# DLRM tower: whole-tile stores of the pairwise products, sample-blocked pair loads, and a new order for the late turn, multiply and output steps

A Trainium2 kernel in raw Bass, reviewed for correctness before it was run.

## The reference

~~~python
import numpy as np
import jax
import jax.numpy as jnp
def _softmax(x, axis=-1):
    return jax.nn.softmax(x, axis=axis)
def _gelu(x):
    return jax.nn.gelu(x, approximate=True)
def _silu(x):
    return jax.nn.silu(x)
def _sigmoid(x):
    return jax.nn.sigmoid(x)
def _layernorm(x, axis=-1, eps=1e-05):
    m = jnp.mean(x, axis=axis, keepdims=True)
    v = jnp.var(x, axis=axis, keepdims=True)
    return (x - m) / jnp.sqrt(v + eps)
def _scatter_add(tgt, idx, src, axis=0):
    return tgt.at[idx].add(src)
def _segment_sum(src, seg, n):
    return jax.ops.segment_sum(src, seg, n)
kernel_name = 'mk_dlrm_tower_d1_rec_r8_aaf8be'
def setup_inputs(seed: int=0):
    np.random.seed(seed)
    _w = jnp.asarray
    def _rec_inputs():
        import jax
        import jax.numpy as jnp
        _tk = jax.random.key(seed)
        ids = jnp.stack([jax.random.randint(jax.random.fold_in(_tk, 200 + f), (512,), 0, v, jnp.int32) for f, v in enumerate([1000, 1250, 125000, 12500, 12500, 1000, 1000, 12500, 12500, 1250, 12500, 1250, 12500, 1250, 1250, 1250, 1000, 1000, 1250, 1250, 12500, 1000, 1250, 1250, 12500, 1250])], axis=1)
        tbl_0 = 0.05 * jax.random.normal(jax.random.fold_in(_tk, 500 + 0), (1000, 128), jnp.float32)
        tbl_1 = 0.05 * jax.random.normal(jax.random.fold_in(_tk, 500 + 1), (1250, 128), jnp.float32)
        tbl_2 = 0.05 * jax.random.normal(jax.random.fold_in(_tk, 500 + 2), (125000, 128), jnp.float32)
        tbl_3 = 0.05 * jax.random.normal(jax.random.fold_in(_tk, 500 + 3), (12500, 128), jnp.float32)
        tbl_4 = 0.05 * jax.random.normal(jax.random.fold_in(_tk, 500 + 4), (12500, 128), jnp.float32)
        tbl_5 = 0.05 * jax.random.normal(jax.random.fold_in(_tk, 500 + 5), (1000, 128), jnp.float32)
        tbl_6 = 0.05 * jax.random.normal(jax.random.fold_in(_tk, 500 + 6), (1000, 128), jnp.float32)
        tbl_7 = 0.05 * jax.random.normal(jax.random.fold_in(_tk, 500 + 7), (12500, 128), jnp.float32)
        tbl_8 = 0.05 * jax.random.normal(jax.random.fold_in(_tk, 500 + 8), (12500, 128), jnp.float32)
        tbl_9 = 0.05 * jax.random.normal(jax.random.fold_in(_tk, 500 + 9), (1250, 128), jnp.float32)
        tbl_10 = 0.05 * jax.random.normal(jax.random.fold_in(_tk, 500 + 10), (12500, 128), jnp.float32)
        tbl_11 = 0.05 * jax.random.normal(jax.random.fold_in(_tk, 500 + 11), (1250, 128), jnp.float32)
        tbl_12 = 0.05 * jax.random.normal(jax.random.fold_in(_tk, 500 + 12), (12500, 128), jnp.float32)
        tbl_13 = 0.05 * jax.random.normal(jax.random.fold_in(_tk, 500 + 13), (1250, 128), jnp.float32)
        tbl_14 = 0.05 * jax.random.normal(jax.random.fold_in(_tk, 500 + 14), (1250, 128), jnp.float32)
        tbl_15 = 0.05 * jax.random.normal(jax.random.fold_in(_tk, 500 + 15), (1250, 128), jnp.float32)
        tbl_16 = 0.05 * jax.random.normal(jax.random.fold_in(_tk, 500 + 16), (1000, 128), jnp.float32)
        tbl_17 = 0.05 * jax.random.normal(jax.random.fold_in(_tk, 500 + 17), (1000, 128), jnp.float32)
        tbl_18 = 0.05 * jax.random.normal(jax.random.fold_in(_tk, 500 + 18), (1250, 128), jnp.float32)
        tbl_19 = 0.05 * jax.random.normal(jax.random.fold_in(_tk, 500 + 19), (1250, 128), jnp.float32)
        tbl_20 = 0.05 * jax.random.normal(jax.random.fold_in(_tk, 500 + 20), (12500, 128), jnp.float32)
        tbl_21 = 0.05 * jax.random.normal(jax.random.fold_in(_tk, 500 + 21), (1000, 128), jnp.float32)
        tbl_22 = 0.05 * jax.random.normal(jax.random.fold_in(_tk, 500 + 22), (1250, 128), jnp.float32)
        tbl_23 = 0.05 * jax.random.normal(jax.random.fold_in(_tk, 500 + 23), (1250, 128), jnp.float32)
        tbl_24 = 0.05 * jax.random.normal(jax.random.fold_in(_tk, 500 + 24), (12500, 128), jnp.float32)
        tbl_25 = 0.05 * jax.random.normal(jax.random.fold_in(_tk, 500 + 25), (1250, 128), jnp.float32)
        _rk = jax.random.fold_in(_tk, 7)
        r_bottom_output = -0.000520686 + 1.00062 * jax.random.normal(jax.random.fold_in(_rk, 101), (512, 128), jnp.float32)
        W_top1 = 0.0456912 * jax.random.normal(jax.random.fold_in(_tk, 801), (479, 512), jnp.float32)
        W_top2 = 0.0441942 * jax.random.normal(jax.random.fold_in(_tk, 802), (512, 256), jnp.float32)
        W_top3 = 0.0625 * jax.random.normal(jax.random.fold_in(_tk, 803), (256, 1), jnp.float32)
        b_top1 = jnp.zeros((512,), jnp.float32)
        b_top2 = jnp.zeros((256,), jnp.float32)
        return (r_bottom_output, ids, tbl_0, tbl_1, tbl_2, tbl_3, tbl_4, tbl_5, tbl_6, tbl_7, tbl_8, tbl_9, tbl_10, tbl_11, tbl_12, tbl_13, tbl_14, tbl_15, tbl_16, tbl_17, tbl_18, tbl_19, tbl_20, tbl_21, tbl_22, tbl_23, tbl_24, tbl_25, W_top1, b_top1, W_top2, b_top2, W_top3)
    r_bottom_output, ids, tbl_0, tbl_1, tbl_2, tbl_3, tbl_4, tbl_5, tbl_6, tbl_7, tbl_8, tbl_9, tbl_10, tbl_11, tbl_12, tbl_13, tbl_14, tbl_15, tbl_16, tbl_17, tbl_18, tbl_19, tbl_20, tbl_21, tbl_22, tbl_23, tbl_24, tbl_25, W_top1, b_top1, W_top2, b_top2, W_top3 = _rec_inputs()
    def _L0_rec_setup():
        import jax, jax.numpy as jnp
        import numpy as np
        NUM_FEATURES = 27
        _TRIU_I, _TRIU_J = np.triu_indices(NUM_FEATURES, k=1)
        key = jax.random.key(seed)
        k1, k2 = jax.random.split(key)
        bottom_output = jax.random.normal(k1, (2048, 128), dtype=jnp.float32)
        embeddings = jax.random.normal(k2, (2048, 26, 128), dtype=jnp.float32)
        return {'bottom_output': bottom_output, 'embeddings': embeddings}
    _L0_rec_all = _L0_rec_setup()
    _L0_rec_in = {k: v for k, v in _L0_rec_all.items() if k in ()}
    del _L0_rec_all
    return {'r_bottom_output': r_bottom_output, 'ids': ids, 'tbl_0': tbl_0, 'tbl_1': tbl_1, 'tbl_2': tbl_2, 'tbl_3': tbl_3, 'tbl_4': tbl_4, 'tbl_5': tbl_5, 'tbl_6': tbl_6, 'tbl_7': tbl_7, 'tbl_8': tbl_8, 'tbl_9': tbl_9, 'tbl_10': tbl_10, 'tbl_11': tbl_11, 'tbl_12': tbl_12, 'tbl_13': tbl_13, 'tbl_14': tbl_14, 'tbl_15': tbl_15, 'tbl_16': tbl_16, 'tbl_17': tbl_17, 'tbl_18': tbl_18, 'tbl_19': tbl_19, 'tbl_20': tbl_20, 'tbl_21': tbl_21, 'tbl_22': tbl_22, 'tbl_23': tbl_23, 'tbl_24': tbl_24, 'tbl_25': tbl_25, 'W_top1': W_top1, 'b_top1': b_top1, 'W_top2': W_top2, 'b_top2': b_top2, 'W_top3': W_top3}
def reference(r_bottom_output, ids, tbl_0, tbl_1, tbl_2, tbl_3, tbl_4, tbl_5, tbl_6, tbl_7, tbl_8, tbl_9, tbl_10, tbl_11, tbl_12, tbl_13, tbl_14, tbl_15, tbl_16, tbl_17, tbl_18, tbl_19, tbl_20, tbl_21, tbl_22, tbl_23, tbl_24, tbl_25, W_top1, b_top1, W_top2, b_top2, W_top3):
    import jax
    import jax.numpy as jnp
    def _L0_rec_ref(bottom_output, embeddings):
        import jax, jax.numpy as jnp
        import numpy as np
        NUM_FEATURES = 27
        _TRIU_I, _TRIU_J = np.triu_indices(NUM_FEATURES, k=1)
        all_emb = jnp.concatenate([bottom_output[:, None, :], embeddings], axis=1)
        gram = jnp.einsum('bfd,bgd->bfg', all_emb, all_emb)
        return gram[:, _TRIU_I, _TRIU_J]
    e = jnp.stack([tbl_0[ids[:, 0]], tbl_1[ids[:, 1]], tbl_2[ids[:, 2]], tbl_3[ids[:, 3]], tbl_4[ids[:, 4]], tbl_5[ids[:, 5]], tbl_6[ids[:, 6]], tbl_7[ids[:, 7]], tbl_8[ids[:, 8]], tbl_9[ids[:, 9]], tbl_10[ids[:, 10]], tbl_11[ids[:, 11]], tbl_12[ids[:, 12]], tbl_13[ids[:, 13]], tbl_14[ids[:, 14]], tbl_15[ids[:, 15]], tbl_16[ids[:, 16]], tbl_17[ids[:, 17]], tbl_18[ids[:, 18]], tbl_19[ids[:, 19]], tbl_20[ids[:, 20]], tbl_21[ids[:, 21]], tbl_22[ids[:, 22]], tbl_23[ids[:, 23]], tbl_24[ids[:, 24]], tbl_25[ids[:, 25]]], axis=1)
    z = _L0_rec_ref(r_bottom_output, e)
    z = z.reshape(z.shape[0], -1)
    h = jnp.concatenate([z, r_bottom_output], axis=1)
    h = jnp.maximum(h @ W_top1 + b_top1, 0.0)
    h = jnp.maximum(h @ W_top2 + b_top2, 0.0)
    y = h @ W_top3
    return y
_drawn_inputs = setup_inputs
def setup_inputs(seed=0):
    import zlib
    import numpy as np
    out = dict(_drawn_inputs(seed))
    spreads = {'b_top1': (0.0, 0.1), 'b_top2': (0.0, 0.1)}
    factors = {}
    for name, (base, spread) in spreads.items():
        noise = np.random.default_rng([zlib.crc32(name.encode()), seed]).standard_normal(out[name].shape)
        drawn = base * np.exp(spread * noise) if base else spread * noise
        out[name] = jnp.asarray(drawn.astype(out[name].dtype))
    for name, factor in factors.items():
        out[name] = (out[name] * factor).astype(out[name].dtype)
    return out
~~~

## The kernel before

This version passed the check below.

~~~python
from contextlib import ExitStack
import numpy as np
import concourse.bass as bass
from concourse import mybir
F32 = mybir.dt.float32
F32R = mybir.dt.float32r
I32 = mybir.dt.int32
ALU = mybir.AluOpType
ACT = mybir.ActivationFunctionType
P = 128
BATCH = 512
TILES = BATCH // P
ROWS_OF = [1000, 1250, 125000, 12500, 12500, 1000, 1000, 12500, 12500, 1250, 12500, 1250, 12500,
           1250, 1250, 1250, 1000, 1000, 1250, 1250, 12500, 1000, 1250, 1250, 12500, 1250]
TABLES = len(ROWS_OF)
FEATURES = TABLES + 1
SLOTS = 28
QUAD = 4
QUADS = P // QUAD
MIXED_PER_SAMPLE = 16
BY_SIZE = sorted(range(TABLES), key=lambda f: ROWS_OF[f])
LOOKUP = BY_SIZE[:TABLES - MIXED_PER_SAMPLE]
MIXED = BY_SIZE[len(LOOKUP):]
SLOT_TABLES = [None] + LOOKUP + MIXED
FIRST_LOOKUP = 1
FIRST_MIXED = FIRST_LOOKUP + len(LOOKUP)
TABLE_PARTS, WIDE_PARTS = 125, 112
CHUNKS_OF = [ROWS_OF[f] // TABLE_PARTS for f in LOOKUP]
MOST_CHUNKS = max(CHUNKS_OF)
CHUNK_KINDS = sorted(set(CHUNKS_OF))
FIRST_CHUNK = [sum(CHUNKS_OF[:i]) for i in range(len(LOOKUP) + 1)]
RAW_RING = 3
SCALAR_CHUNKS_OF = [2] * len(LOOKUP)
SCALAR_CHUNKS = max(SCALAR_CHUNKS_OF)
VECTOR_CHUNKS_OF = [c - s for c, s in zip(CHUNKS_OF, SCALAR_CHUNKS_OF)]
FIRST_SCALAR = [sum(SCALAR_CHUNKS_OF[:i]) for i in range(len(LOOKUP) + 1)]
FIRST_VECTOR = [sum(VECTOR_CHUNKS_OF[:i]) for i in range(len(LOOKUP) + 1)]
FIRST_START = 1 + len(CHUNK_KINDS)
ONCE = 2
ONE_HOT_RING = 6
assert all(c % ONCE == 0 for c in VECTOR_CHUNKS_OF) and ONE_HOT_RING % ONCE == 0
WARM_UPS = (8, 2)
BANK = 512
GATHER_QUADS = P // MIXED_PER_SAMPLE // QUAD
GATHERS = BATCH // QUAD // GATHER_QUADS
TILE_GATHERS = GATHERS // TILES
FULL = 4
GATHERS_OF = [FULL] * (GATHERS // FULL - 1) + [3, 1]
BLOCKS = len(GATHERS_OF)
FIRST_GATHER = [sum(GATHERS_OF[:b]) for b in range(BLOCKS + 1)]
SAMPLE_ROWS = 32
PRODUCT_ROWS = (QUAD - 1) * SAMPLE_ROWS + SLOTS
QUAD_COLUMNS = 32
SPAN = 13
OTHERS = FEATURES - 1
ROWS = SLOTS * OTHERS
PARTS = [(0, 4), (4, 8), (8, 12), (12, 17)]
EARLY_PARTS = 3
FILLERS = 0
LATE_ORDER = "mmmmm tmm mmmm ttm oooom otoom oooot otot mmmo ooooooo"
HIDDEN1, HIDDEN2 = 512, 256
OUTS1, OUTS2 = HIDDEN1 // P, HIDDEN2 // P
OUTS = OUTS1 + OUTS2 + 1
PER_CHUNK = 4
SPARE = P - PER_CHUNK * OTHERS
PAIR_LOADS = [(0, OTHERS * i, i, OTHERS, 3, PER_CHUNK, FEATURES) for i in range(PER_CHUNK)]
PAIR_LOADS += [(0, PER_CHUNK * OTHERS, SPAN - 1, SPARE, 1, 0, FEATURES),
               (1, PER_CHUNK * OTHERS, SPAN - 1 + SPARE * FEATURES, OTHERS - SPARE, 1, 0, FEATURES),
               (2, PER_CHUNK * OTHERS, SPAN, SPAN, 1, 0, 1)]
LAST_PART = len(PARTS) - 1
POOL_STORES, POOL_LOADS = [QUAD - 1], PAIR_LOADS[-2:]
ACT_STORES, ACT_LOADS = [QUAD - 2], PAIR_LOADS[3:5]
CHUNK_ROWS = [P, PER_CHUNK * OTHERS + OTHERS - SPARE, PER_CHUNK * OTHERS + SPAN]
PAIR_CHUNKS = len(CHUNK_ROWS)
CHUNK_START = [sum(CHUNK_ROWS[:c]) for c in range(PAIR_CHUNKS + 1)]
PAIRS = CHUNK_START[-1]
TURN_BANKS, PRODUCT_BANKS, LAYER_BANKS = [0, 1], [2, 3, 4, 5], [6, 7]
IDS_BANKS = [(2, 3), (4, 5)]
ID_ROWS, ID_COLUMNS = len(LOOKUP) + 1, BATCH + 2 * len(LOOKUP)
def halves_of(i):
    return [slice(0, CHUNKS_OF[i] // 2), slice(CHUNKS_OF[i] // 2, CHUNKS_OF[i])]
def highs(i, half=1):
    return i + 1 + (half if i == 0 else 1)
def tile_of(b):
    return FIRST_GATHER[b] // TILE_GATHERS
def quads_of(b):
    first = FIRST_GATHER[b] - tile_of(b) * TILE_GATHERS
    return slice(first * GATHER_QUADS, (first + GATHERS_OF[b]) * GATHER_QUADS)
def plan():
    steps, turned = [], 0
    def turn_up_to(n):
        nonlocal turned
        while turned <= min(n, BLOCKS - 1):
            steps.append(("turn", turned))
            turned += 1
    for i in range(len(LOOKUP)):
        steps.append(("lookup", i))
        if i >= 2:
            turn_up_to(i - 1)
    turn_up_to(len(LOOKUP) - 1)
    late = {"t": ("turn", turned), "m": ("multiply", 0), "o": ("output", 0)}
    for letter in LATE_ORDER.replace(" ", ""):
        steps.append(late[letter])
        late[letter] = (late[letter][0], late[letter][1] + 1)
    assert EARLY_PARTS == LAST_PART
    assert [n for _, n in late.values()] == [BLOCKS, BLOCKS, EARLY_PARTS * OUTS]
    steps += [("layers", p) for p in range(EARLY_PARTS, len(PARTS))]
    return steps
PLAN = plan()
LAST_LOOKUP = PLAN.index(("lookup", len(LOOKUP) - 1))
COPIER = [1 if PLAN.index(("turn", n)) <= LAST_LOOKUP else n % 2 for n in range(BLOCKS)]
def copies(n):
    return COPIER[:n + 1].count(COPIER[n])
def kept_by(which, blocks):
    return (blocks + 1 - which) // 2
def layer_turns(n):
    return n // 2 + 1
def bank_of(n):
    part, k = divmod(n, OUTS)
    if part < EARLY_PARTS:
        return LAYER_BANKS[n % 2]
    return (PRODUCT_BANKS + LAYER_BANKS + TURN_BANKS)[k]
def bank_user(n):
    return max((m for m in range(n) if bank_of(m) == bank_of(n)), default=None)
def columns_of(p):
    first, end = PARTS[p]
    return slice(*(FIRST_GATHER[b] * GATHER_QUADS * QUAD for b in (first, end)))
def width(p):
    return columns_of(p).stop - columns_of(p).start
def tile_and_quads(p):
    first, end = PARTS[p]
    return tile_of(first), slice(quads_of(first).start, quads_of(end - 1).stop)
def hardware_stores(p):
    return [j for j in range(QUAD) if p < LAST_PART or j not in POOL_STORES]
def sync_stores(p):
    return [j for j in hardware_stores(p) if p < LAST_PART or j not in ACT_STORES]
def hardware_loads(p):
    return [load for load in PAIR_LOADS if p < LAST_PART or load not in POOL_LOADS]
def sync_loads(p):
    return [load for load in hardware_loads(p) if p < LAST_PART or load not in ACT_LOADS]
def pair_order():
    number = {}
    for f in range(FEATURES):
        for g in range(f + 1, FEATURES):
            number[f, g] = len(number)
    feature = [0] + [f + 1 for f in SLOT_TABLES[1:]]
    order = np.zeros(PAIRS, np.int64)
    for chunk, part, row, rows, chunks, chunk_step, step in PAIR_LOADS:
        for c in range(chunks):
            for r in range(rows):
                f, g = divmod(row + c * chunk_step + r * step, OTHERS)
                f, g = feature[f], feature[g + 1]
                order[CHUNK_START[chunk + c] + part + r] = number[min(f, g), max(f, g)]
    assert sorted(order) == list(range(len(number)))
    return order
def dlrm_tower(nc, dense, lookup_ids, lookup_tables, mixed_ids, mixed_table, starts,
               w1, b1, w2, b2, w3, out):
    with ExitStack() as ctx:
        def sb(name, shape, dt=F32):
            return ctx.enter_context(nc.sbuf_tensor(name, shape, dt))
        def psum(name, shape):
            return ctx.enter_context(nc.psum_tensor(name, shape, F32))
        def sem(name):
            return ctx.enter_context(nc.semaphore(name))
        starts_sb = sb("starts_sb", [P, FIRST_START + FIRST_SCALAR[-1]])
        mixed_ids_sb = sb("mixed_ids_sb", [P, GATHERS], I32)
        mixed_rows_sb = sb("mixed_rows_sb", [P, GATHERS], I32)
        ids_raw = sb("ids_raw", [ID_ROWS, ID_COLUMNS], I32)
        ids_rows = sb("ids_rows", [ID_ROWS, ID_COLUMNS], F32R)
        lookup_ids_sb = sb("lookup_ids_sb", [P, RAW_RING, BATCH], I32)
        identity = sb("identity", [P, P])
        mixed_sb = sb("mixed_sb", [P, GATHERS, P])
        raw = sb("raw", [P, RAW_RING, MOST_CHUNKS, P])
        high = sb("high", [P, 2, MOST_CHUNKS, P], F32R)
        low = sb("low", [P, 2, MOST_CHUNKS, P], F32R)
        one_hot = sb("one_hot", [P, ONE_HOT_RING, BATCH], F32R)
        scalar_one_hot = sb("scalar_one_hot", [P, 2, SCALAR_CHUNKS, BATCH], F32R)
        distance = sb("distance", [P, SCALAR_CHUNKS, BATCH])
        turned = sb("turned", [P, TILES, QUADS, QUAD, SLOTS])
        dense_turned = sb("dense_turned", [P, BATCH])
        products = sb("products", [PRODUCT_ROWS, 2, OTHERS, QUADS])
        pairs = sb("pairs", [P, PAIR_CHUNKS, BATCH])
        w1_sb = sb("w1_sb", [P, PAIR_CHUNKS + 1, HIDDEN1])
        w2_sb = sb("w2_sb", [P, OUTS1, HIDDEN2])
        w3_sb = sb("w3_sb", [P, OUTS2])
        b1_sb = sb("b1_sb", [P, OUTS1])
        b2_sb = sb("b2_sb", [P, OUTS2])
        hidden1 = sb("hidden1", [P, OUTS1, P])
        hidden2 = sb("hidden2", [P, OUTS2, P])
        y_sb = sb("y_sb", [1, BATCH])
        products_dram = nc.dram_tensor("products_dram", (ROWS * BATCH,), F32, kind="Internal").ap()
        banks = psum("banks", [P, 8, BANK])
        turn_ps = banks[:, TURN_BANKS[0]:TURN_BANKS[-1] + 1, :].rearrange("p b (k d) -> p b k d", k=QUAD)
        product_ps = banks[:, PRODUCT_BANKS[0]:PRODUCT_BANKS[-1] + 1, :].rearrange(
            "p b (k d) -> p b k d", d=QUAD_COLUMNS)
        lookup_ps = banks[:, LAYER_BANKS[0]:LAYER_BANKS[-1] + 1, :]
        starts_in, mixed_ids_in = sem("starts_in"), sem("mixed_ids_in")
        scalar_ids_in = [sem(f"scalar_ids_in_{i}") for i in range(len(LOOKUP))]
        lookup_ids_in, ids_rounded, ids_spread = sem("lookup_ids_in"), sem("ids_rounded"), sem("ids_spread")
        table_in = [sem(f"table_in_{i}") for i in range(len(LOOKUP))]
        dense_in, dense_spread, w1_in, w2_in, small_in = sem("dense_in"), sem("dense_spread"), sem("w1_in"), sem("w2_in"), sem("small_in")
        ones_set, identity_set, padding_set = sem("ones_set"), sem("identity_set"), sem("padding_set")
        mixed_rows_set = sem("mixed_rows_set")
        mixed_gathered = [sem(f"mixed_gathered_{b}") for b in range(BLOCKS)]
        high_set, low_set = sem("high_set"), sem("low_set")
        one_hot_set, scalar_one_hot_set, distance_set = sem("one_hot_set"), sem("scalar_one_hot_set"), sem("distance_set")
        chunk_used = sem("chunk_used")
        lookup_copied = sem("lookup_copied")
        group_turned = sem("group_turned")
        copied = [sem("copied_by_vector"), sem("copied_by_scalar")]
        block_multiplied = sem("block_multiplied")
        kept = [sem("kept_by_vector"), sem("kept_by_scalar")]
        stored = [sem(f"stored_{p}") for p in range(len(PARTS))]
        pairs_in = [sem(f"pairs_in_{p}") for p in range(len(PARTS))]
        stored_by_pool, pairs_in_by_pool = sem("stored_by_pool"), sem("pairs_in_by_pool")
        layer_done = sem("layer_done")
        layer_taken = [sem("layer_taken_by_vector"), sem("layer_taken_by_scalar")]
        y_stored = sem("y_stored")
        block = ctx.enter_context(nc.Block())
        def sample_rows(j):
            return slice(j * SAMPLE_ROWS, j * SAMPLE_ROWS + SLOTS)
        def store_part(eng, p, samples, signal):
            for k, keeper in enumerate(kept):
                eng.wait_ge(keeper, kept_by(k, PARTS[p][1]))
            t, quads = tile_and_quads(p)
            n = quads.stop - quads.start
            start = ROWS * columns_of(p).start
            for j in samples:
                eng.dma_start(
                    bass.AP(products_dram.tensor, start + j * n,
                            [[OTHERS * width(p), SLOTS], [width(p), OTHERS], [1, n]]),
                    products[sample_rows(j), t % 2, :, quads]).then_inc(signal, 16)
        def load_part(eng, p, loads, signal):
            eng.wait_ge(stored[p], 16 * len(hardware_stores(p)))
            if p == LAST_PART:
                eng.wait_ge(stored_by_pool, 16 * len(POOL_STORES))
            start = ROWS * columns_of(p).start
            for chunk, part, row, rows, chunks, chunk_step, step in loads:
                eng.dma_start(pairs[part:part + rows, chunk:chunk + chunks, columns_of(p)],
                              bass.AP(products_dram.tensor, start + row * width(p),
                                      [[step * width(p), rows], [chunk_step * width(p), chunks], [1, width(p)]])
                              ).then_inc(signal, 16)
        @block.gpsimd
        def _(pool):
            pool.memset(identity[:], 1.0).then_inc(ones_set, 1)
            pool.wait_ge(ones_set, 1)
            pool.affine_select(out=identity[:], in_=identity[:], compare_op=ALU.is_equal, fill=0.0, base=0,
                               pattern=[[-1, P]], channel_multiplier=1).then_inc(identity_set, 1)
            pool.wait_ge(mixed_rows_set, 1)
            for b in range(BLOCKS):
                for n in range(FIRST_GATHER[b], FIRST_GATHER[b + 1]):
                    pool.indirect_dma_start(
                        mixed_sb[:, n, :], None, mixed_table,
                        bass.IndirectOffsetOnAxis(ap=mixed_rows_sb[:, n:n + 1], axis=0),
                    ).then_inc(mixed_gathered[b], 16)
                    pool.engine_nop()
            store_part(pool, LAST_PART, POOL_STORES, stored_by_pool)
            load_part(pool, LAST_PART, POOL_LOADS, pairs_in_by_pool)
        @block.sync
        def _(sp):
            def load_table(i):
                for first, end in ((0, WIDE_PARTS), (WIDE_PARTS, TABLE_PARTS)):
                    sp.dma_start(raw[first:end, i % RAW_RING, 0:CHUNKS_OF[i], :].rearrange("p c d -> p (c d)"),
                                 lookup_tables[i].rearrange("(p c) d -> p (c d)", p=TABLE_PARTS)[first:end, :]
                                 ).then_inc(table_in[i], 16)
            def load_scalar_ids(i):
                sp.dma_start(lookup_ids_sb[:, i % RAW_RING, :],
                             lookup_ids[i:i + 1, 0:BATCH].to_broadcast([P, BATCH])).then_inc(scalar_ids_in[i], 16)
            sp.dma_start(mixed_ids_sb[:], mixed_ids).then_inc(mixed_ids_in, 16)
            load_table(0)
            load_scalar_ids(0)
            sp.dma_start(dense_turned[:], dense).then_inc(dense_in, 16)
            for i in range(1, RAW_RING):
                load_table(i)
                load_scalar_ids(i)
            for i in range(RAW_RING, len(LOOKUP)):
                sp.wait_ge(high_set, highs(i - RAW_RING))
                sp.wait_ge(low_set, 2 * (i - RAW_RING + 1))
                load_table(i)
                sp.wait_ge(distance_set, FIRST_SCALAR[i - RAW_RING + 1])
                load_scalar_ids(i)
            for c, rows in enumerate(CHUNK_ROWS + [P]):
                start = sum(CHUNK_ROWS[:c])
                sp.dma_start(w1_sb[0:rows, c, :], w1[start:start + rows, :]).then_inc(w1_in, 16)
            sp.dma_start(w2_sb[:], w2.rearrange("(c p) n -> p c n", p=P)).then_inc(w2_in, 16)
            sp.dma_start(w3_sb[:], w3).then_inc(small_in, 16)
            sp.dma_start(b1_sb[:], b1).then_inc(small_in, 16)
            sp.dma_start(b2_sb[:], b2).then_inc(small_in, 16)
            for p in range(len(PARTS)):
                store_part(sp, p, sync_stores(p), stored[p])
                load_part(sp, p, sync_loads(p), pairs_in[p])
            for which in range(2):
                n = len(PARTS) * OUTS - 1 - which
                sp.wait_ge(layer_taken[n % 2], layer_turns(n))
            sp.dma_start(out, y_sb[:]).then_inc(y_stored, 16)
            sp.wait_ge(y_stored, 16)
        @block.tensor
        def _(pe):
            def spread_ids(i):
                for less, bank in enumerate(IDS_BANKS[i % 2]):
                    column = BATCH + ONCE * i + less
                    last = pe.matmul(banks[0:TABLE_PARTS, bank, :],
                                     ids_rows[:, column:column + 1].to_broadcast([ID_ROWS, TABLE_PARTS]),
                                     ids_rows[:, 0:BATCH], start=True, stop=True)
                last.then_inc(ids_spread, 1)
            def lookup(i):
                if 1 <= i < len(LOOKUP) - 1:
                    spread_ids(i + 1)
                if i >= 2:
                    pe.wait_ge(lookup_copied, i - 1)
                for c in range(CHUNKS_OF[i]):
                    if c == 0:
                        pe.wait_ge(high_set, highs(i, 0))
                        pe.wait_ge(low_set, 2 * i + 1)
                    elif c == halves_of(i)[1].start:
                        pe.wait_ge(high_set, highs(i))
                        pe.wait_ge(low_set, 2 * i + 2)
                    if c < VECTOR_CHUNKS_OF[i]:
                        n = FIRST_VECTOR[i] + c
                        pe.wait_ge(one_hot_set, n + 1)
                        columns = one_hot[0:TABLE_PARTS, n % ONE_HOT_RING, :]
                    else:
                        k = c - VECTOR_CHUNKS_OF[i]
                        pe.wait_ge(scalar_one_hot_set, i + 1)
                        columns = scalar_one_hot[0:TABLE_PARTS, i % 2, k, :]
                    pe.matmul(lookup_ps[:, i % 2, :], high[0:TABLE_PARTS, i % 2, c, :], columns,
                              start=(c == 0), stop=False)
                    last = pe.matmul(lookup_ps[:, i % 2, :], low[0:TABLE_PARTS, i % 2, c, :], columns,
                                     start=False, stop=(c == CHUNKS_OF[i] - 1))
                    last.then_inc(chunk_used, 1)
            def turn(n):
                pe.wait_ge(mixed_gathered[n], 16 * GATHERS_OF[n])
                sources = [mixed_sb[:, i, :] for i in range(FIRST_GATHER[n], FIRST_GATHER[n + 1])]
                if n >= 2:
                    pe.wait_ge(copied[COPIER[n - 2]], copies(n - 2))
                for k, source in enumerate(sources):
                    last = pe.transpose(turn_ps[:, n % 2, k, :], source, identity[:])
                last.then_inc(group_turned, 1)
            def multiply(b):
                t, quads = tile_of(b), quads_of(b)
                if b == 0:
                    pe.wait_ge(padding_set, 1)
                    pe.wait_ge(dense_spread, 1)
                    pe.wait_ge(lookup_copied, len(LOOKUP))
                pe.wait_ge(copied[COPIER[b]], copies(b))
                user = b - len(PRODUCT_BANKS)
                if user >= 0:
                    pe.wait_ge(kept[user % 2], kept_by(user % 2, user + 1))
                for k in range(quads.stop - quads.start):
                    q = quads.start + k
                    for j in range(QUAD):
                        last = pe.matmul(product_ps[sample_rows(j), b % len(PRODUCT_BANKS), k, 0:OTHERS],
                                         turned[:, t, q, j, :], turned[:, t, q, j, 1:FEATURES],
                                         start=True, stop=True)
                last.then_inc(block_multiplied, 1)
            def out(n, rows=P):
                return banks[0:rows, bank_of(n), 0:width(n // OUTS)]
            def open_bank(n):
                if bank_user(n) is not None:
                    pe.wait_ge(layer_taken[bank_user(n) % 2], layer_turns(bank_user(n)))
                elif bank_of(n) in TURN_BANKS:
                    group = BLOCKS - 2 + (BLOCKS + bank_of(n)) % 2
                    pe.wait_ge(copied[COPIER[group]], copies(group))
                elif bank_of(n) in PRODUCT_BANKS:
                    for k, keeper in enumerate(kept):
                        pe.wait_ge(keeper, kept_by(k, BLOCKS))
            def await_taken(n):
                pe.wait_ge(layer_taken[n % 2], layer_turns(n))
            def await_pairs(p):
                pe.wait_ge(pairs_in[p], 16 * len(hardware_loads(p)))
                if p == LAST_PART:
                    pe.wait_ge(pairs_in_by_pool, 16 * len(POOL_LOADS))
            def add_dense(n):
                p, h = divmod(n, OUTS)
                t, quads = tile_and_quads(p)
                samples = dense_turned[:, t * P:(t + 1) * P].rearrange("d (j q) -> d j q", j=QUAD)[:, :, quads]
                pe.matmul(out(n).rearrange("h (j q) -> h j q", j=QUAD), w1_sb[:, PAIR_CHUNKS, h * P:(h + 1) * P],
                          samples, start=True, stop=False)
            def add_pairs(n):
                p, h = divmod(n, OUTS)
                for c, rows in enumerate(CHUNK_ROWS):
                    last = pe.matmul(out(n), w1_sb[0:rows, c, h * P:(h + 1) * P], pairs[0:rows, c, columns_of(p)],
                                     start=False, stop=(c == PAIR_CHUNKS - 1))
                return last
            def add_hidden1(n, c):
                p, k = divmod(n, OUTS)
                h = k - OUTS1
                return pe.matmul(out(n), w2_sb[:, c, h * P:(h + 1) * P], hidden1[:, c, 0:width(p)],
                                 start=(c == 0), stop=(c == OUTS1 - 1))
            def y(n):
                p = n // OUTS
                for c in range(OUTS2):
                    await_taken(p * OUTS + OUTS1 + c)
                    last = pe.matmul(out(n, 1), w3_sb[:, c:c + 1], hidden2[:, c, 0:width(p)],
                                     start=(c == 0), stop=(c == OUTS2 - 1))
                return last
            def output(n):
                p, k = divmod(n, OUTS)
                open_bank(n)
                if k < OUTS1:
                    add_dense(n)
                    await_pairs(p)
                    last = add_pairs(n)
                elif k < OUTS1 + OUTS2:
                    for c in range(OUTS1):
                        await_taken(p * OUTS + c)
                        last = add_hidden1(n, c)
                else:
                    last = y(n)
                last.then_inc(layer_done, 1)
            def layers(p):
                first = p * OUTS
                for n in range(first, first + OUTS1):
                    open_bank(n)
                    add_dense(n)
                for _ in range(FILLERS):
                    pe.matmul(banks[:, TURN_BANKS[1], 0:P], identity[:], identity[:], start=True, stop=True)
                await_pairs(p)
                for n in range(first, first + OUTS1):
                    add_pairs(n).then_inc(layer_done, 1)
                for n in range(first + OUTS1, first + OUTS1 + OUTS2):
                    open_bank(n)
                    for c in range(OUTS1 - 1):
                        await_taken(first + c)
                        add_hidden1(n, c)
                await_taken(first + OUTS1 - 1)
                for n in range(first + OUTS1, first + OUTS1 + OUTS2):
                    add_hidden1(n, OUTS1 - 1).then_inc(layer_done, 1)
                open_bank(first + OUTS - 1)
                y(first + OUTS - 1).then_inc(layer_done, 1)
            pe.wait_ge(identity_set, 1)
            for _ in range(WARM_UPS[0]):
                pe.matmul(turn_ps[:, 0, 0, :], identity[:], identity[:], start=True, stop=True)
            pe.wait_ge(ids_rounded, 1)
            spread_ids(0)
            spread_ids(1)
            for _ in range(WARM_UPS[1]):
                pe.matmul(turn_ps[:, 0, 0, :], identity[:], identity[:], start=True, stop=True)
            for step, n in PLAN:
                if step == "lookup":
                    lookup(n)
                elif step == "turn":
                    turn(n)
                elif step == "multiply":
                    multiply(n)
                elif step == "output":
                    if n == 0:
                        pe.wait_ge(dense_in, 16)
                        pe.wait_ge(w1_in, 16 * (PAIR_CHUNKS + 1))
                        pe.wait_ge(w2_in, 16)
                        pe.wait_ge(small_in, 16 * 3)
                    output(n)
                else:
                    layers(n)
        def copy_group(copy, eng, which, n):
            if COPIER[n] != which:
                return
            eng.wait_ge(group_turned, n + 1)
            copy(turned[:, tile_of(n), quads_of(n), :, FIRST_MIXED:FEATURES],
                 turn_ps[:, n % 2, 0:GATHERS_OF[n], :].rearrange("p i (q j f) -> p (i q) j f", q=GATHER_QUADS, j=QUAD)
                 ).then_inc(copied[which], 1)
        def keep(copy, eng, which, b):
            if b % 2 != which:
                return
            t = tile_of(b)
            eng.wait_ge(block_multiplied, b + 1)
            if t >= 2 and tile_of(b - 2) < t:
                eng.wait_ge(stored[t - 2], 16 * len(hardware_stores(t - 2)))
            quads = quads_of(b)
            copy(products[:, t % 2, :, quads].rearrange("p g q -> p q g"),
                 product_ps[0:PRODUCT_ROWS, b % len(PRODUCT_BANKS), 0:quads.stop - quads.start, 0:OTHERS]
                 ).then_inc(kept[which], 1)
        def take_output(copy, relu, eng, which, n):
            if n % 2 != which:
                return
            p, k = divmod(n, OUTS)
            eng.wait_ge(layer_done, n + 1)
            source = banks[:, bank_of(n), 0:width(p)]
            if k < OUTS1:
                done = relu(hidden1[:, k, 0:width(p)], source, b1_sb[:, k:k + 1])
            elif k < OUTS1 + OUTS2:
                done = relu(hidden2[:, k - OUTS1, 0:width(p)], source, b2_sb[:, k - OUTS1:k - OUTS1 + 1])
            else:
                t, quads = tile_and_quads(p)
                done = copy(y_sb[:, t * P:(t + 1) * P].rearrange("o (j q) -> o j q", j=QUAD)[:, :, quads],
                            source[0:1, :].rearrange("o (j q) -> o j q", j=QUAD))
            done.then_inc(layer_taken[which], 1)
        @block.vector
        def _(dve):
            def relu(dst, src, bias):
                return dve.tensor_scalar(dst, src, bias, 0.0, ALU.add, ALU.max)
            def make_one_hot(i, c, once):
                n = FIRST_VECTOR[i] + c
                if n + once > ONE_HOT_RING:
                    freed = n + once - 1 - ONE_HOT_RING
                    table = max(m for m in range(i + 1) if FIRST_VECTOR[m] <= freed)
                    dve.wait_ge(chunk_used, FIRST_CHUNK[table] + freed - FIRST_VECTOR[table] + 1)
                kind = 1 + CHUNK_KINDS.index(CHUNKS_OF[i])
                first = IDS_BANKS[i % 2][0]
                dve.tensor_scalar(one_hot[0:TABLE_PARTS, n % ONE_HOT_RING:n % ONE_HOT_RING + once, :],
                                  banks[0:TABLE_PARTS, first:first + once, :],
                                  float(-c), starts_sb[0:TABLE_PARTS, kind:kind + 1],
                                  ALU.add, ALU.is_equal).then_inc(one_hot_set, once)
            def make_one_hots(i):
                dve.wait_ge(ids_spread, i + 1)
                make_one_hot(i, 0, ONCE)
                dve.wait_ge(table_in[i], 16 * 2)
                if i >= 2:
                    dve.wait_ge(chunk_used, FIRST_CHUNK[i - 1])
                for half, chunks in enumerate(halves_of(i)):
                    dve.wait_ge(high_set, highs(i, half))
                    dve.tensor_tensor(low[0:TABLE_PARTS, i % 2, chunks, :],
                                      raw[0:TABLE_PARTS, i % RAW_RING, chunks, :],
                                      high[0:TABLE_PARTS, i % 2, chunks, :].bitcast(F32), ALU.subtract
                                      ).then_inc(low_set, 1)
                    make_one_hot(i, ONCE + half, 1)
                for c in range(ONCE + 2, VECTOR_CHUNKS_OF[i], ONCE):
                    make_one_hot(i, c, ONCE)
            dve.memset(turned[:, :, :, :, FEATURES:SLOTS].rearrange("p t q j f -> p (t q j) f"), 0.0
                       ).then_inc(padding_set, 1)
            dve.wait_ge(mixed_ids_in, 16)
            dve.wait_ge(starts_in, 16)
            dve.tensor_scalar(mixed_rows_sb[:], mixed_ids_sb[:], starts_sb[:, 0:1], None, ALU.add
                              ).then_inc(mixed_rows_set, 1)
            for step, n in PLAN:
                if step == "lookup":
                    make_one_hots(n)
                elif step == "turn":
                    copy_group(dve.tensor_copy, dve, 0, n)
                elif step == "multiply":
                    keep(dve.tensor_copy, dve, 0, n)
                elif step == "output":
                    if n == 0:
                        dve.wait_ge(small_in, 16 * 3)
                    take_output(dve.tensor_copy, relu, dve, 0, n)
                else:
                    for k in range(OUTS):
                        take_output(dve.tensor_copy, relu, dve, 0, n * OUTS + k)
        @block.scalar
        def _(act):
            def relu(dst, src, bias):
                return act.activation(dst, src, ACT.Relu, bias=bias)
            def round_table(i):
                act.wait_ge(table_in[i], 16 * 2)
                if i >= 2:
                    act.wait_ge(chunk_used, FIRST_CHUNK[i - 1])
                for chunks in halves_of(i) if i == 0 else [slice(0, CHUNKS_OF[i])]:
                    act.copy(high[0:TABLE_PARTS, i % 2, chunks, :],
                             raw[0:TABLE_PARTS, i % RAW_RING, chunks, :]).then_inc(high_set, 1)
            def make_one_hots(i):
                act.wait_ge(scalar_ids_in[i], 16)
                if i >= 1:
                    act.wait_ge(scalar_one_hot_set, i)
                for k in range(SCALAR_CHUNKS_OF[i]):
                    n = FIRST_SCALAR[i] + k
                    act.activation(distance[0:TABLE_PARTS, k, :], lookup_ids_sb[0:TABLE_PARTS, i % RAW_RING, :],
                                   ACT.Square, bias=starts_sb[0:TABLE_PARTS, FIRST_START + n:FIRST_START + n + 1]
                                   ).then_inc(distance_set, 1)
                act.wait_ge(distance_set, FIRST_SCALAR[i + 1])
                if i >= 2:
                    act.wait_ge(chunk_used, FIRST_CHUNK[i - 1])
                chunks = slice(0, SCALAR_CHUNKS_OF[i])
                act.activation(scalar_one_hot[0:TABLE_PARTS, i % 2, chunks, :], distance[0:TABLE_PARTS, chunks, :],
                               ACT.Relu, bias=1.0, scale=-1.0).then_inc(scalar_one_hot_set, 1)
            def copy_lookup(i):
                act.wait_ge(chunk_used, FIRST_CHUNK[i + 1])
                act.copy(turned[:, :, :, :, FIRST_LOOKUP + i].rearrange("p t q j -> p t j q"),
                         lookup_ps[:, i % 2, :].rearrange("p (t j q) -> p t j q", t=TILES, j=QUAD)
                         ).then_inc(lookup_copied, 1)
            act.dma_start(starts_sb[:], starts).then_inc(starts_in, 16)
            act.dma_start(ids_raw[:], lookup_ids).then_inc(lookup_ids_in, 16)
            act.wait_ge(lookup_ids_in, 16)
            act.copy(ids_rows[:], ids_raw[:]).then_inc(ids_rounded, 1)
            round_table(0)
            act.wait_ge(starts_in, 16)
            make_one_hots(0)
            round_table(1)
            make_one_hots(1)
            act.wait_ge(dense_in, 16)
            act.copy(turned[:, :, :, :, 0].rearrange("p t q j -> p t j q"),
                     dense_turned[:].rearrange("p (t j q) -> p t j q", t=TILES, j=QUAD)).then_inc(dense_spread, 1)
            for step, n in PLAN:
                if step == "lookup":
                    copy_lookup(n)
                    if n + 2 < len(LOOKUP):
                        round_table(n + 2)
                        make_one_hots(n + 2)
                elif step == "turn":
                    copy_group(act.copy, act, 1, n)
                elif step == "multiply":
                    keep(act.copy, act, 1, n)
                    if n == BLOCKS - 1:
                        store_part(act, LAST_PART, ACT_STORES, stored[LAST_PART])
                elif step == "output":
                    if n == 0:
                        act.wait_ge(small_in, 16 * 3)
                    take_output(act.copy, relu, act, 1, n)
                else:
                    load_part(act, LAST_PART, ACT_LOADS, pairs_in[LAST_PART])
                    for k in range(OUTS):
                        take_output(act.copy, relu, act, 1, n * OUTS + k)
def kernel(**inputs):
    import numpy as np
    import concourse.bacc as bacc
    from concourse import mybir
    from concourse.bass_utils import run_bass_kernel_spmd
    nc = bacc.Bacc("TRN2", target_bir_lowering=False, num_devices=1)
    arrays = {}
    def arg(name, array):
        arrays["in_" + name] = a = np.ascontiguousarray(array)
        return nc.dram_tensor("in_" + name, a.shape, mybir.dt.from_np(a.dtype), kind="ExternalInput").ap()
    def columns(v):
        return np.asarray(v).reshape(-1, P).T
    ids = np.asarray(inputs["ids"])
    tables = [np.asarray(inputs[f"tbl_{f}"]) for f in range(TABLES)]
    mixed_ids = ids[:, MIXED].reshape(TILES, QUAD, TILE_GATHERS, GATHER_QUADS, MIXED_PER_SAMPLE)
    mixed_ids = mixed_ids.transpose(3, 1, 4, 0, 2).reshape(P, GATHERS)
    lookup_ids = np.zeros((ID_ROWS, ID_COLUMNS), ids.dtype)
    lookup_ids[:-1, :BATCH], lookup_ids[-1, :BATCH] = ids[:, LOOKUP].T, 1
    for less in range(ONCE):
        lookup_ids[:-1, BATCH + less::ONCE], lookup_ids[-1, BATCH + less::ONCE] = np.eye(len(LOOKUP)), -less
    starts = np.zeros((P, FIRST_START + FIRST_SCALAR[-1]), np.float32)
    table_start = [sum(ROWS_OF[f] for f in MIXED[:i]) for i in range(MIXED_PER_SAMPLE)]
    starts[:, 0] = np.tile(np.array(table_start), GATHER_QUADS * QUAD)
    for k, chunks in enumerate(CHUNK_KINDS):
        starts[:, 1 + k] = np.arange(P) * chunks
    for i, chunks in enumerate(CHUNKS_OF):
        for k in range(SCALAR_CHUNKS_OF[i]):
            starts[:, FIRST_START + FIRST_SCALAR[i] + k] = -(np.arange(P) * chunks + VECTOR_CHUNKS_OF[i] + k)
    w1 = np.asarray(inputs["W_top1"])
    w1 = np.concatenate([w1[:PAIRS][pair_order()], w1[PAIRS:]])
    out = nc.dram_tensor("out_y", (1, BATCH), F32, kind="ExternalOutput").ap()
    dlrm_tower(
        nc, arg("dense", np.asarray(inputs["r_bottom_output"]).T),
        arg("lookup_ids", lookup_ids), [arg(f"tbl_{f}", tables[f]) for f in LOOKUP],
        arg("mixed_ids", mixed_ids), arg("mixed_table", np.concatenate([tables[f] for f in MIXED])),
        arg("starts", starts), arg("w1", w1), arg("b1", columns(inputs["b_top1"])),
        arg("w2", inputs["W_top2"]), arg("b2", columns(inputs["b_top2"])),
        arg("w3", columns(inputs["W_top3"])), out)
    result = run_bass_kernel_spmd(nc, [arrays], core_ids=[0])
    return np.asarray(result.results[0]["out_y"]).reshape(BATCH, 1)
~~~

## The change

The change moves each batch tile's pairwise products to DRAM in one large store of all 124 product rows, instead of four stores per part. The pair loads then gather all four sample groups through an extra access-pattern dimension. Consecutive diagonals are placed in neighbouring chunks, so the first four loads read contiguous runs of three 32-sample blocks. `LATE_ORDER` is rewritten to suit the new store and load timing: the first three tiles' products are multiplied early and the outputs follow.

~~~diff
--- before.py
+++ after.py
@@ -52,27 +52,27 @@
 PRODUCT_ROWS = (QUAD - 1) * SAMPLE_ROWS + SLOTS
 QUAD_COLUMNS = 32
 SPAN = 13
 OTHERS = FEATURES - 1
-ROWS = SLOTS * OTHERS
+ROW = OTHERS * QUADS
 PARTS = [(0, 4), (4, 8), (8, 12), (12, 17)]
 EARLY_PARTS = 3
 FILLERS = 0
-LATE_ORDER = "mmmmm tmm mmmm ttm oooom otoom oooot otot mmmo ooooooo"
+LATE_ORDER = "mmmmt mmmmmmmmt toooooom toooom oootto otm mmoooooo"
 HIDDEN1, HIDDEN2 = 512, 256
 OUTS1, OUTS2 = HIDDEN1 // P, HIDDEN2 // P
 OUTS = OUTS1 + OUTS2 + 1
 PER_CHUNK = 4
 SPARE = P - PER_CHUNK * OTHERS
-PAIR_LOADS = [(0, OTHERS * i, i, OTHERS, 3, PER_CHUNK, FEATURES) for i in range(PER_CHUNK)]
+PAIR_LOADS = [(0, OTHERS * i, 3 * i, OTHERS, 3, 1, FEATURES) for i in range(PER_CHUNK)]
 PAIR_LOADS += [(0, PER_CHUNK * OTHERS, SPAN - 1, SPARE, 1, 0, FEATURES),
                (1, PER_CHUNK * OTHERS, SPAN - 1 + SPARE * FEATURES, OTHERS - SPARE, 1, 0, FEATURES),
                (2, PER_CHUNK * OTHERS, SPAN, SPAN, 1, 0, 1)]
 LAST_PART = len(PARTS) - 1
-POOL_STORES, POOL_LOADS = [QUAD - 1], PAIR_LOADS[-2:]
-ACT_STORES, ACT_LOADS = [QUAD - 2], PAIR_LOADS[3:5]
+POOL_LOADS, ACT_LOADS = PAIR_LOADS[-2:], PAIR_LOADS[3:5]
 CHUNK_ROWS = [P, PER_CHUNK * OTHERS + OTHERS - SPARE, PER_CHUNK * OTHERS + SPAN]
 PAIR_CHUNKS = len(CHUNK_ROWS)
+assert PAIR_CHUNKS == 3
 CHUNK_START = [sum(CHUNK_ROWS[:c]) for c in range(PAIR_CHUNKS + 1)]
 PAIRS = CHUNK_START[-1]
 TURN_BANKS, PRODUCT_BANKS, LAYER_BANKS = [0, 1], [2, 3, 4, 5], [6, 7]
 IDS_BANKS = [(2, 3), (4, 5)]
@@ -129,12 +129,8 @@
     return columns_of(p).stop - columns_of(p).start
 def tile_and_quads(p):
     first, end = PARTS[p]
     return tile_of(first), slice(quads_of(first).start, quads_of(end - 1).stop)
-def hardware_stores(p):
-    return [j for j in range(QUAD) if p < LAST_PART or j not in POOL_STORES]
-def sync_stores(p):
-    return [j for j in hardware_stores(p) if p < LAST_PART or j not in ACT_STORES]
 def hardware_loads(p):
     return [load for load in PAIR_LOADS if p < LAST_PART or load not in POOL_LOADS]
 def sync_loads(p):
     return [load for load in hardware_loads(p) if p < LAST_PART or load not in ACT_LOADS]
@@ -178,18 +174,18 @@
         distance = sb("distance", [P, SCALAR_CHUNKS, BATCH])
         turned = sb("turned", [P, TILES, QUADS, QUAD, SLOTS])
         dense_turned = sb("dense_turned", [P, BATCH])
         products = sb("products", [PRODUCT_ROWS, 2, OTHERS, QUADS])
-        pairs = sb("pairs", [P, PAIR_CHUNKS, BATCH])
+        pairs = sb("pairs", [P, TILES, QUAD, PAIR_CHUNKS, QUADS])
         w1_sb = sb("w1_sb", [P, PAIR_CHUNKS + 1, HIDDEN1])
         w2_sb = sb("w2_sb", [P, OUTS1, HIDDEN2])
         w3_sb = sb("w3_sb", [P, OUTS2])
         b1_sb = sb("b1_sb", [P, OUTS1])
         b2_sb = sb("b2_sb", [P, OUTS2])
         hidden1 = sb("hidden1", [P, OUTS1, P])
         hidden2 = sb("hidden2", [P, OUTS2, P])
         y_sb = sb("y_sb", [1, BATCH])
-        products_dram = nc.dram_tensor("products_dram", (ROWS * BATCH,), F32, kind="Internal").ap()
+        products_dram = nc.dram_tensor("products_dram", (TILES * PRODUCT_ROWS * ROW,), F32, kind="Internal").ap()
         banks = psum("banks", [P, 8, BANK])
         turn_ps = banks[:, TURN_BANKS[0]:TURN_BANKS[-1] + 1, :].rearrange("p b (k d) -> p b k d", k=QUAD)
         product_ps = banks[:, PRODUCT_BANKS[0]:PRODUCT_BANKS[-1] + 1, :].rearrange(
             "p b (k d) -> p b k d", d=QUAD_COLUMNS)
@@ -211,36 +207,30 @@
         block_multiplied = sem("block_multiplied")
         kept = [sem("kept_by_vector"), sem("kept_by_scalar")]
         stored = [sem(f"stored_{p}") for p in range(len(PARTS))]
         pairs_in = [sem(f"pairs_in_{p}") for p in range(len(PARTS))]
-        stored_by_pool, pairs_in_by_pool = sem("stored_by_pool"), sem("pairs_in_by_pool")
+        pairs_in_by_pool = sem("pairs_in_by_pool")
         layer_done = sem("layer_done")
         layer_taken = [sem("layer_taken_by_vector"), sem("layer_taken_by_scalar")]
         y_stored = sem("y_stored")
         block = ctx.enter_context(nc.Block())
         def sample_rows(j):
             return slice(j * SAMPLE_ROWS, j * SAMPLE_ROWS + SLOTS)
-        def store_part(eng, p, samples, signal):
+        def store_part(eng, p):
             for k, keeper in enumerate(kept):
                 eng.wait_ge(keeper, kept_by(k, PARTS[p][1]))
-            t, quads = tile_and_quads(p)
-            n = quads.stop - quads.start
-            start = ROWS * columns_of(p).start
-            for j in samples:
+            eng.dma_start(bass.AP(products_dram.tensor, p * PRODUCT_ROWS * ROW, [[ROW, PRODUCT_ROWS], [1, ROW]]),
+                          products[:, p % 2, :, :].rearrange("r g q -> r (g q)")).then_inc(stored[p], 16)
+        def load_part(eng, p, loads, signal):
+            eng.wait_ge(stored[p], 16)
+            start = p * PRODUCT_ROWS * ROW
+            for chunk, part, row, rows, chunks, chunk_step, step in loads:
+                assert chunks == 1 or chunk_step == 1
                 eng.dma_start(
-                    bass.AP(products_dram.tensor, start + j * n,
-                            [[OTHERS * width(p), SLOTS], [width(p), OTHERS], [1, n]]),
-                    products[sample_rows(j), t % 2, :, quads]).then_inc(signal, 16)
-        def load_part(eng, p, loads, signal):
-            eng.wait_ge(stored[p], 16 * len(hardware_stores(p)))
-            if p == LAST_PART:
-                eng.wait_ge(stored_by_pool, 16 * len(POOL_STORES))
-            start = ROWS * columns_of(p).start
-            for chunk, part, row, rows, chunks, chunk_step, step in loads:
-                eng.dma_start(pairs[part:part + rows, chunk:chunk + chunks, columns_of(p)],
-                              bass.AP(products_dram.tensor, start + row * width(p),
-                                      [[step * width(p), rows], [chunk_step * width(p), chunks], [1, width(p)]])
-                              ).then_inc(signal, 16)
+                    pairs[part:part + rows, p, :, chunk:chunk + chunks, :].rearrange("r j c q -> r j (c q)"),
+                    bass.AP(products_dram.tensor, start + row * QUADS,
+                            [[step * QUADS, rows], [SAMPLE_ROWS * ROW, QUAD], [1, chunks * QUADS]])
+                ).then_inc(signal, 16)
         @block.gpsimd
         def _(pool):
             pool.memset(identity[:], 1.0).then_inc(ones_set, 1)
             pool.wait_ge(ones_set, 1)
@@ -253,9 +243,8 @@
                         mixed_sb[:, n, :], None, mixed_table,
                         bass.IndirectOffsetOnAxis(ap=mixed_rows_sb[:, n:n + 1], axis=0),
                     ).then_inc(mixed_gathered[b], 16)
                     pool.engine_nop()
-            store_part(pool, LAST_PART, POOL_STORES, stored_by_pool)
             load_part(pool, LAST_PART, POOL_LOADS, pairs_in_by_pool)
         @block.sync
         def _(sp):
             def load_table(i):
@@ -286,9 +275,9 @@
             sp.dma_start(w3_sb[:], w3).then_inc(small_in, 16)
             sp.dma_start(b1_sb[:], b1).then_inc(small_in, 16)
             sp.dma_start(b2_sb[:], b2).then_inc(small_in, 16)
             for p in range(len(PARTS)):
-                store_part(sp, p, sync_stores(p), stored[p])
+                store_part(sp, p)
                 load_part(sp, p, sync_loads(p), pairs_in[p])
             for which in range(2):
                 n = len(PARTS) * OUTS - 1 - which
                 sp.wait_ge(layer_taken[n % 2], layer_turns(n))
@@ -378,10 +367,10 @@
                           samples, start=True, stop=False)
             def add_pairs(n):
                 p, h = divmod(n, OUTS)
                 for c, rows in enumerate(CHUNK_ROWS):
-                    last = pe.matmul(out(n), w1_sb[0:rows, c, h * P:(h + 1) * P], pairs[0:rows, c, columns_of(p)],
-                                     start=False, stop=(c == PAIR_CHUNKS - 1))
+                    last = pe.matmul(out(n).rearrange("h (j q) -> h j q", j=QUAD), w1_sb[0:rows, c, h * P:(h + 1) * P],
+                                     pairs[0:rows, p, :, c, :], start=False, stop=(c == PAIR_CHUNKS - 1))
                 return last
             def add_hidden1(n, c):
                 p, k = divmod(n, OUTS)
                 h = k - OUTS1
@@ -464,9 +453,9 @@
                 return
             t = tile_of(b)
             eng.wait_ge(block_multiplied, b + 1)
             if t >= 2 and tile_of(b - 2) < t:
-                eng.wait_ge(stored[t - 2], 16 * len(hardware_stores(t - 2)))
+                eng.wait_ge(stored[t - 2], 16)
             quads = quads_of(b)
             copy(products[:, t % 2, :, quads].rearrange("p g q -> p q g"),
                  product_ps[0:PRODUCT_ROWS, b % len(PRODUCT_BANKS), 0:quads.stop - quads.start, 0:OTHERS]
                  ).then_inc(kept[which], 1)
@@ -588,10 +577,8 @@
                 elif step == "turn":
                     copy_group(act.copy, act, 1, n)
                 elif step == "multiply":
                     keep(act.copy, act, 1, n)
-                    if n == BLOCKS - 1:
-                        store_part(act, LAST_PART, ACT_STORES, stored[LAST_PART])
                 elif step == "output":
                     if n == 0:
                         act.wait_ge(small_in, 16 * 3)
                     take_output(act.copy, relu, act, 1, n)
~~~

## The check

The check is the build for the chip, then a run in the instruction-level simulator with its race detector on. The run must end, and the outputs must be finite and agree with the reference within bounds. The ways it can end:

A. it passes
B. a data race: two accesses to the same memory (SBUF, PSUM or DRAM) that nothing orders, a PSUM bank conflict among them
C. a semaphore race: a wait that different increments can meet, or an increment or clear that is not ordered with a wait and can change what the wait sees
D. deadlock or hang: instructions wait on each other for ever, whether the build finds the cycle, the simulator stops, or the run times out
E. NaN or inf turns up in an output or on the way
F. wrong values: finite, but they differ from the reference by more than the check allows
G. a read of memory that was never written or still holds another tile's data, or an access out of bounds
H. the build refuses the kernel: no space, an operand or instruction that the hardware rules do not allow, or a check of the builder such as low-precision accumulation
I. the chip stops the program with an error

## The review, before the run

**Store layout, safe.** `products` is `[124, 2, 26, 32]` and `ROW` is 832. Part p equals tile p, because the blocks split 0–3, 4–7, 8–11 and 12–16, so `products[:, p % 2, :, :]` is the right half. Each part has its own DRAM region of 124·832 elements inside `TILES * PRODUCT_ROWS * ROW`.

**Gap rows, safe.** Rows 28–31, 60–63 and 92–95 now reach DRAM. `keep` already copied them from PSUM, where `spread_ids` had written partitions 0–124 over all 512 columns of banks 2–5. They are written and finite, and no load reads them.

**Load layout, safe.** Row index f·26+g sits at offset (f·26+g)·32, and sample group j adds `SAMPLE_ROWS * ROW`. With `chunk_step` 1, three chunks form one run of 96 elements, which matches `(c q)` in `pairs`. The first four loads now cover diagonals 3i to 3i+2, still 0–11. `pair_order` uses the same tuples to permute W_top1 and asserts that the result is a permutation.

**DMA counts, safe.** `stored[p]` gets one increment of 16, and every reader waits for 16. `pairs_in[p]` gets 7·16 for early parts. The last part gets 3·16 from SP and 2·16 from ACT, plus 2·16 on the Pool semaphore; `await_pairs` asks for exactly these. The skill's DMA page says that only the full count means the data has landed, and each wait here asks for the full count.

**Reuse of `products`, safe.** Blocks 8 and 9 wait on `stored[0]`, and 12 and 13 on `stored[1]`, one wait per keeper engine.

**Matmul operands, safe.** `pairs[0:rows, p, :, c, :]` is `[rows, 4, 32]`, and the output is viewed as `(j q)`. That is the column order `add_dense` already uses. SBUF size is unchanged, at 1536 elements per partition for `pairs`.

**Step order, the place that deserves the least trust.** There are 10 lookups. `turn_up_to(len(LOOKUP) - 1)` leaves turns 0–9 emitted, so the first `t` in `LATE_ORDER` is turn 10. `BLOCKS` is 17. The new string holds 7 t, 17 m and 21 o, so the assertion on totals passes. That assertion does not check relative order.

- `mmmmt` gives multiplies 0–3, then turn 10.
- `mmmmmmmmt` gives multiplies 4–11, then turn 11.

Multiply 11 therefore stands before turn 11 on the tensor engine. `multiply(b)` begins with `pe.wait_ge(copied[COPIER[b]], copies(b))`.

Turns 0–7 precede the last lookup, so their `COPIER` is 1. Later turns use n % 2, so `COPIER[11]` is 1. `copies(11)` counts turns 0–7, 9 and 11, which is 10.

Before turn 11, the scalar engine can make only 9 of those copies. The tenth is `copy_group` for n = 11, which waits for `group_turned` to reach 12. The tensor engine sends that increment only in `turn(11)`, behind the blocked wait.

The scalar engine walks the same `PLAN`. It stops even earlier, in `keep` for b = 11, waiting for `block_multiplied` to reach 12. Each engine waits on the other, and neither queue can pass its wait. SP then waits for the third tile's products, and the output is never stored.

The old order put `ttm` around this point, so turns 11 and 12 came before multiply 11. Every multiply there had its turn in front of it.

Multiplies 0–10 satisfy the rule, as turn 10 precedes multiply 10. Bank reuse among them is covered by `kept`, and no race or bad read is seen before the stall. The build sees legal instructions.

Chances: A 3%, B 1%, C 1%, D 90%, E 0.5%, F 1%, G 1%, H 2%, I 0.5%.

Forecast: D

## The result

The version deadlocked.

~~~text
DeadlockException: Deadlock detected!
simulate(): machine quiescent with 8 timeline(s) still parked — deadlock:
  core 0 I-1206: parked on SemWait { wait: SyncWait { sync_type: semaphore, id: 160, ant_name: Some("copied_by_scalar"), wait_mode: sem_ge_imm, wait_value: Some(10), wait_reg: None }, receive_overhead_ns: 12 }
  core 0 I-1776: parked on SemWait { wait: SyncWait { sync_type: semaphore, id: 158, ant_name: Some("group_turned"), wait_mode: sem_ge_imm, wait_value: Some(13), wait_reg: None }, receive_overhead_ns: 7 }
  core 0 I-1778: parked on DeviceAcquire { device: Engine { engine: DVE, component: WAIT_STAGE }, role: OTHER, parts: DeviceParts { mask: 65535, mode: 0 } }
  core 0 I-1972: parked on SemWait { wait: SyncWait { sync_type: semaphore, id: 161, ant_name: Some("block_multiplied"), wait_mode: sem_ge_imm, wait_value: Some(12), wait_reg: None }, receive_overhead_ns: 8 }
  core 0 I-1974: parked on DeviceAcquire { device: Engine { engine: Activation, component: WAIT_STAGE }, role: OTHER, parts: DeviceParts { mask: 65535, mode: 0 } }
  core 0 I-1976: parked on DeviceAcquire { device: Engine { engine: Activation, component: WAIT_STAGE }, role: OTHER, parts: DeviceParts { mask: 65535, mode: 0 } }
  core 0 I-313: parked on SemWait { wait: SyncWait { sync_type: semaphore, id: 167, ant_name: Some("stored_3"), wait_mode: sem_ge_imm, wait_value: Some(16), wait_reg: None }, receive_overhead_ns: 8 }
  core 0 I-402: parked on SemWait { wait: SyncWait { sync_type: semaphore, id: 163, ant_name: Some("kept_by_scalar"), wait_mode: sem_ge_imm, wait_value: Some(6), wait_reg: None }, receive_overhead_ns: 0 }
  Core 0: ACT waits for PE, PE waits for ACT.
  Core 0: ACT is stuck at I-1972 (TensorCopy, kernel.py:459): block_multiplied (Sem161) is 11 and must be >= 12. PE I-1238 (Matmult, kernel.py:341) would add 1, but comes 32 instructions after I-1206, where PE is stuck; 5 more instructions would add to it.
  Core 0: PE is stuck at I-1206 (EventSemaphore, just before kernel.py:341): copied_by_scalar (Sem160) is 9 and must be >= 10. ACT I-1974 (TensorCopy, kernel.py:448) would add 1, but comes 1 instruction after I-1972, where ACT is stuck; 2 more instructions would add to it.
  Core 0: SP is stuck at I-402 (DMACopy, kernel.py:221): kept_by_scalar (Sem163) is 5 and must be >= 6. ACT I-1972 (TensorCopy, kernel.py:459) would add 1, but ACT is stuck at it; 2 more instructions would add to it.
[cut]
~~~

## The repair

A later version passed the same check. Against the failing version:

~~~diff
--- before.py
+++ after.py
@@ -57,7 +57,7 @@
 PARTS = [(0, 4), (4, 8), (8, 12), (12, 17)]
 EARLY_PARTS = 3
 FILLERS = 0
-LATE_ORDER = "mmmmt mmmmmmmmt toooooom toooom oootto otm mmoooooo"
+LATE_ORDER = "mmt mmmmmt mmmmmt oooooom toooom ooo ttoo tmmm oooooo"
 HIDDEN1, HIDDEN2 = 512, 256
 OUTS1, OUTS2 = HIDDEN1 // P, HIDDEN2 // P
 OUTS = OUTS1 + OUTS2 + 1
~~~

## Why

The fault is in the new step order, `LATE_ORDER = "mmmmt mmmmmmmmt toooooom toooom oootto otm mmoooooo"`. It puts multiply 11 before turn 11, the step whose result multiply 11 needs.

Count the letters. `plan()` has emitted turns 0 to 9 before the late part, so the first `t` is turn 10. `mmmmt` is multiplies 0 to 3 and turn 10. `mmmmmmmmt` is eight multiplies, 4 to 11, and then turn 11.

The tensor engine's order is therefore the wait in `multiply(11)`, its matmuls, then `turn(11)`. The wait is `pe.wait_ge(copied[COPIER[b]], copies(b))`. `COPIER[11]` is 1, and `copies(11)` counts turns 0 to 7, 9 and 11, which makes 10. The tool shows this wait at I-1206: `copied_by_scalar (Sem160) is 9 and must be >= 10`.

The scalar engine walks the same `PLAN`. Its order is `keep` for block 11, then `copy_group` for turn 11. `keep` waits by `eng.wait_ge(block_multiplied, b + 1)`, which is 12; the tool shows it at I-1972 with the semaphore at 11.

So PE at I-1206 waits for the tenth scalar copy, I-1974, which stands behind I-1972. ACT at I-1972 waits for the last matmul of block 11, I-1238. That block has 8 quads of 4 samples, so 32 matmuls, which matches `comes 32 instructions after I-1206`.

There is a second barrier. Even if ACT could pass `keep`, `copy_group` for turn 11 needs `group_turned` at 12, which only `turn(11)` on PE raises, behind the same wait.

The other parked semaphore waits follow:
- The `group_turned` wait for 13 is the vector engine's copy of turn 12.
- SP, in the store of part 2, needs `kept_by_scalar` at 6 and has 5, because `kept_by(1, 12)` is 6.
- The `stored_3` wait for 16 fits the Pool queue's loads of the last part, which are downstream of the stopped stores.

The assertion in `plan()` compares only the totals of turns, multiplies and outputs. The string holds 7, 17 and 21, so the assertion passes.

The repair changes one line. In `"mmt mmmmmt mmmmmt oooooom toooom ooo ttoo tmmm oooooo"`, turn 10 follows multiply 1, turn 11 follows multiply 6, and multiplies 7 to 11 come next. Turn 12 precedes multiply 12, turn 13 precedes multiply 13, and turns 14 to 16 precede multiplies 14 to 16. Every turn now stands before its multiply on all engines, so the cycle is gone. This is a cure: no wait or increment was touched.

Only moving turn 11 ahead of multiply 11 is needed for the deadlock. In the failing string, turns 10 and 12 to 16 already preceded their multiplies. The other moves of `t`, `m` and `o` are scheduling. A smaller repair would be `mmmmmmmtm` in place of `mmmmmmmmt` (not run).

The whole-tile stores, the `pairs` layout and the load tuples stayed as they were, and the repaired version passed. They are not part of this fault. No run above shows which of the two orders is faster, or whether the smaller repair passes.

## On a chip

Very probably it would hang on a chip as well: the waits are the kernel's own and the missing increments stand behind them, which the Trainium skill's "Debugging Trainium Hangs" lists as a cause of kernel hangs. Its PSUM page says that ScalarE's queue is strict FIFO and that matmuls start in program order, so neither engine could step past its wait. No chip run is shown.

## The review in hindsight

The review was right. The deciding step was counting the letters of `LATE_ORDER` into step numbers: "Multiply 11 therefore stands before turn 11 on the tensor engine." It then put numbers on the wait, 10 scalar copies needed against 9 available. The tool printed exactly these, and the `block_multiplied` wait for 12 as well.

It also saw that the totals assertion says nothing of relative order, and that the scalar engine stops in `keep` before it reaches the copy. Its statement that SP stalls on the third tile's products matches I-402.

The parts it called safe in the store, the loads and the matmul views were left unchanged by the repair, and that version passed. No real flaw shows in the argument.

## What to carry to other kernels

When a change rewrites an order string or plan that several engines walk, expand it into numbered steps and check that each producer stands before its consumer on every engine. An assertion on how many steps of each kind there are does not check their order. For the first pair out of order, compute the wait value and count the increments that can come before it; if the missing one can come only after that same wait has passed, the kernel stops.
